# A change to a kernel

A Trainium2 kernel in raw Bass. Each change is traced through the code before it is run; then its result is given, and at the end why.

## The inputs

From the reference program:

~~~python
kernel_name = 'mk_sandwich_d4_jaxref_r8_8b810b'
~~~

The reference program's inputs, by name, type and shape:

~~~text
L0_attn_x: float32 [8, 256, 128]
L0_attn_W_in: float32 [128, 416]
L0_attn_conv_k: float32 [4, 1, 160]
L0_attn_theta: float32 [1, 1, 32, 4, 8]
L0_attn_decay_slopes: float32 [28]
L0_attn_anchor_slopes: float32 [4]
L0_attn_score_scale: float32 [32]
L0_attn_W_re: float32 [4, 4]
L0_attn_W_im: float32 [4, 4]
L0_attn_norm_scale: float32 [8]
L0_attn_W_out: float32 [128, 128]
L0_ffn_w1: float32 [8, 512, 128]
L0_ffn_w2: float32 [8, 128, 256]
L0_ffn_router_w: float32 [8, 128]
L1_attn_Wqkv: float32 [384, 128]
L1_attn_bqkv: float32 [384]
L1_attn_Wout: float32 [128, 128]
L1_attn_bout: float32 [128]
L1_ffn_Wr: float32 [8, 128]
L1_ffn_W1: float32 [8, 128, 512]
L1_ffn_b1: float32 [8, 512]
L1_ffn_W2: float32 [8, 512, 128]
L1_ffn_b2: float32 [8, 128]
L2_attn_W_attn: float32 [128, 384]
L2_attn_W_proj: float32 [128, 128]
L2_ffn_ln1_weight: float32 [128]
L2_ffn_ln1_bias: float32 [128]
L2_ffn_ln2_weight: float32 [128]
L2_ffn_ln2_bias: float32 [128]
L2_ffn_qkv_weight: float32 [192, 128]
L2_ffn_proj_weight: float32 [128, 128]
L2_ffn_router_weight: float32 [128, 8]
L2_ffn_moe_w1: float32 [8, 128, 256]
L2_ffn_moe_w2: float32 [8, 256, 128]
L3_attn_Wc_down: float32 [128, 64]
L3_attn_Wq_up: float32 [64, 128]
L3_attn_Wkv_up: float32 [64, 16]
L3_attn_Wc_proj: float32 [128, 128]
L3_ffn_w_gate: float32 [16, 128]
L3_ffn_w1_e: float32 [16, 64, 128]
L3_ffn_w3_e: float32 [16, 64, 128]
L3_ffn_w2_e: float32 [16, 128, 64]
L3_ffn_w1_s: float32 [128, 128]
L3_ffn_w3_s: float32 [128, 128]
L3_ffn_w2_s: float32 [128, 128]
~~~

## The kernel

This version passes the check below. Parts that the changes do not touch are left out, as marked.

~~~python
from contextlib import ExitStack
import numpy as np
import concourse.bass as bass
from concourse import mybir
ALU = mybir.AluOpType
ACT = mybir.ActivationFunctionType
AX = mybir.AxisListType
F32 = mybir.dt.float32
BF16 = mybir.dt.bfloat16
POOL_GROUPS = 3
P = 128
NB, L = 8, 256
T = L // P
D = 128
EPS = 1e-5
(L0_ATTN, L0_FFN, L1_ATTN, L1_FFN, L2_ATTN, L2_FFN, L3_ATTN, L3_FFN) = range(8)
RUN = tuple(range(8))
# ... lines 18 to 25 stand in the diff
SM_SCALE = 1.0 / float(np.sqrt(np.float32(HD)))
PARTS = 7 * HD
AUG = 3
# ... lines 29 to 39 left out
class Pack:
    def __init__(self, fields):
        self.at, n = {}, 0
        for name, width in fields:
            self.at[name] = (n, width)
# ... lines 45 to 54 stand in the diff
    "l2a": Pack([("wqkv", 3 * D), ("wout", D)]),
    "l2f": Pack([("ln1w", 1), ("ln1b", 1), ("ln2w", 1), ("ln2b", 1), ("qkv", 192), ("proj", D),
# ... lines 57 to 62 left out
def block_program(nc, x, packs, packs_bf, out):
    ctx = ExitStack()
    with ctx:
        def sb(name, shape, dt=F32):
            return ctx.enter_context(nc.sbuf_tensor(name, shape, dt))
        def sem(name):
            return ctx.enter_context(nc.semaphore(name))
        W = {n: sb("w_" + n, [P, pk.width]) for n, pk in PACKS.items()}
        W["cbf"] = sb("w_cbf", [P, PACKS_BF["cbf"].width], BF16)
        def w(pack, name):
            a, n = (PACKS.get(pack) or PACKS_BF[pack]).at[name]
            return W[pack][:, a:a + n]
# ... lines 75 to 81 stand in the diff
        tn = sb("tn", [P, T, D])
        mhalf = sb("mhalf", [P, T])
        eps = sb("eps", [P, T])
        warm_t = sb("warm_t", [P, 1])
# ... lines 86 to 104 stand in the diff
        VA = sb("VA", [P, T, NH, VW])
# ... lines 106 to 113 stand in the diff
        VAs = (VA[:], flat2[:, T * NH * VW:2 * T * NH * VW].rearrange("p (t a w) -> p t a w", t=T, a=NH))
        vfs = (vf[:], cb_flat[:, 4 * 384:4 * 384 + T * NH * HD].rearrange("p (n d) -> p n d", d=HD))
# ... lines 116 to 121 stand in the diff
        latT = sb("latT", [64, L])
        cbf_f = PT[:].rearrange("p a b -> p (a b)")
# ... lines 124 to 127 left out
        lg, ex = sb("lg", [P, T, E16]), sb("ex", [P, T, E16])
# ... lines 129 to 135 left out
        mbf, cum = sb("mbf", [P, T, E8], BF16), sb("cum", [P, E8], BF16)
# ... lines 137 to 146 left out
        ao, aoT = sb("ao", [P, T * NH, HD]), sb("aoT", [P, L])
        PS = ctx.enter_context(nc.psum_tensor("PS", [P, 8, 512], F32))
# ... lines 149 to 154 stand in the diff
        ROUTE_AT = {L0_FFN: 3, L1_FFN: 2, L3_FFN: 1}
        EXP_AT = {L0_FFN: 4, L1_FFN: 1, L3_FFN: 1}
        x_rest = sem("x_rest")
        x_in, w_in, wb_in, st_out = sem("x_in"), {n: sem("in_" + n) for n in PACKS}, sem("in_cbf"), sem("st_out")
        consts, cbf_ready, second_sets = sem("consts"), sem("cbf_ready"), sem("second_sets")
        pool_turn, dve_turn = sem("pool_turn"), sem("dve_turn")
# ... lines 161 to 168 stand in the diff
        FF = {l: {n: sem(f"f{l}_{n}") for n in ("gate ge gx g y o oc " + own).split()}
              for l, own in ((L0_FFN, "hn sg"), (L1_FFN, "hn"), (L2_FFN, "c rk"), (L3_FFN, "hn sg cn c cT"))}
        m_ld, m_kp, m_vp = sem("m_ld"), sem("m_kp"), sem("m_vp")
        m_xst, m_xrs, m_st, m_rs, m_n1, m_tr, m_n1T, m_qkv, m_sc, m_ex, m_ao, m_aT, m_aTs, m_y = (
            sem("m_" + n) for n in "xst xrs st rs n1 tr n1T qkv sc ex ao aT aTs y".split())
        run = RUN
        order = {l: n for n, l in enumerate(run)}
        head0, k = {}, 0
# ... lines 177 to 181 left out
        tail0, k = {}, 0
# ... lines 183 to 186 left out
        res0 = {l: NB * n for n, l in enumerate([a for a in run if a in (L0_ATTN, L1_ATTN, L2_ATTN, L3_ATTN)])}
        AHEAD = 3
        FIRST_HALF = {L1_ATTN: 2, L3_ATTN: 2}
        COPIES = {L1_ATTN: 4, L2_ATTN: 4, L3_ATTN: 3}
        LOADS = {L1_ATTN: 2, L2_ATTN: 2, L3_ATTN: 1}
        KEY_HEADS = {L1_ATTN: NH, L2_ATTN: NH, L3_ATTN: 1}
# ... lines 193 to 205 left out
        def split_keys(engine, l):
            nk = KEY_HEADS[l]
            kn = slice(0, T * NH, NH) if nk == 1 else slice(0, T * NH)
            cur, dst = kf[:, 0:T * nk], KS[:].rearrange("p n (s d) -> p n s d", d=HD)[:, kn]
# ... lines 210 to 251 left out
        def _(sp):
            xt = x.rearrange("b (t p) d -> p (b t) d", p=P)
            first = 2 * T
# ... lines 255 to 265 left out
            sp.dma_start(yt[:, early_tiles:, :], X[:, early_tiles:, :]).then_inc(st_out, 16)
            sp.wait_ge(st_out, 32)
        @block.gpsimd
        def _(pool):
# ... lines 270 to 276 left out
            def tail_rstd(count):
                rstd(tl_stat, tl_rstd, count, tmv, tve, trs)
            pool.memset(mhalf[:], -0.5)
            pool.memset(eps[:], EPS)
# ... lines 281 to 287 stand in the diff
            pool.memset(KC[:], 0.0)
# ... lines 289 to 295 stand in the diff
            for l in run:
                if own_head(l):
                    head_rstd(head0[l] + 1)
                if l in (L1_ATTN, L3_ATTN):
                    a, nk = AT[l], KEY_HEADS[l]
                    def values_for(u, par):
# ... lines 302 to 304 left out
                        pool.sem_inc(pool_turn, 1)
# ... lines 306 to 352 left out
                if l == L2_FFN:
                    def inner_rstd(u):
                        rstd(m_st, m_rs, u + 1, nmv, nve, nrs)
                    def products(u):
                        mine = range(T * NG - POOL_GROUPS, T * NG)
                        pool.wait_ge(m_ld, u + 1)
                        for n in mine:
                            ins = key_products(pool, u, n)
                        ins.then_inc(m_kp, 1)
                        pool.wait_ge(m_ex, u + 1)
                        for n in mine:
                            ins = value_products(pool, u, n)
                        ins.then_inc(m_vp, 1)
# ... lines 366 to 378 left out
                if l in FF:
                    head_rstd(head0[l] + 2)
                    if l == L0_FFN:
                        pool.wait_ge(x_done, 1 + tail0[l])
# ... lines 383 to 387 left out
                    with pool.Fori(0, NB - 1) as i:
                        tail_rstd(i + (tail0[l] + 1))
# ... lines 390 to 407 stand in the diff
            def warm(func):
                act.drain()
                act.activation(warm_t[:], one_c[:], func)
            def head_copy(l, count, plain=False):
                act.wait_ge(hd_tr, count)
                if l == L2_FFN and not plain:
                    act.activation(hT[:], TR, ACT.Identity, scale=w("l2f", "ln2w"),
                                   bias=w("l2f", "ln2b")).then_inc(hd_hT, 1)
                else:
                    act.activation(hT[:], TR, ACT.Copy).then_inc(hd_hT, 1)
            act.wait_ge(consts, 1)
            for l in run:
                if own_head(l):
# ... lines 421 to 477 stand in the diff
                    def latent(u):
                        act.wait_ge(a["lat"], u + 1)
                        act.activation(latT[:], PS[0:64, 7, 0:L], ACT.Copy).then_inc(a["lats"], 1)
                    def parts_copy(u, n, dst, bank=7):
                        act.wait_ge(a["tr"], u * ntr + (n + 1))
                        act.activation(dst, PSB[:, bank, 0:dst.shape[1] * L].rearrange("p (a b) -> p a b", b=L),
                                       ACT.Copy).then_inc(a["kq"], 1)
                    def maxima_copy(u, k, par):
                        act.wait_ge(a["mtr"], u * 2 + (k + 1))
                        act.activation(QTs[par][:, k * half:(k + 1) * half, :],
                                       PSB[:, 7, :].rearrange("p (a b) -> p a b", b=L), ACT.Copy).then_inc(a["mev"], 1)
                    def outputs(u):
                        act.wait_ge(a["pv"], u * QUADS + QUADS)
                        act.activation(OT, PS[:, 4:6, :].rearrange("p a b -> p (a b)"), ACT.Copy).then_inc(a["ot"], 1)
# ... lines 492 to 494 left out
                    def weigh(u, hh):
# ... lines 496 to 498 left out
                        act.activation(P8[:, hh % 8, 0:width], PS[:, hh % 2, 0:width], ACT.Exp,
                                       scale=SM_SCALE).then_inc(a["pt"], 1)
# ... lines 501 to 621 left out
                else:
# ... lines 623 to 634 left out
                    with act.Fori(0, NB) as i:
                        for c in range(n_chunks):
# ... lines 637 to 641 left out
                            else:
                                act.wait_ge(f["o"], i * n_chunks + (c + 1))
                                for b in range(2):
                                    j = 2 * c + b
                                    ins = act.activation(y[:, c % 2, b * L:(b + 1) * L],
                                                         PS[:, 2 * (c % 2), b * L:(b + 1) * L], func,
                                                         bias=w("l1f", "b1")[:, j:j + 1])
# ... lines 649 to 666 left out
        def _(pe):
            ident = w("const", "ident")
            identb = w("cbf", "ident")
            def head_transpose(l, i):
                pe.wait_ge(hd_h, i + (head0[l] + 2))
                for t in range(T):
                    ins = pe.transpose(TR[:, t * P:(t + 1) * P], h[:, t, :], ident)
                ins.then_inc(hd_tr, 1)
            pe.wait_ge(w_in["const"], 16)
            pe.sem_inc(x_done, 1)
            for l in run:
                if own_head(l):
                    pe.wait_ge(hd_h, head0[l] + 1)
                    if head0[l]:
                        pe.wait_ge(hd_hT, head0[l])
# ... lines 682 to 686 left out
                if order[l]:
                    pe.wait_ge(x_done, 1 + tail0[l])
                def unit_ready(i):
                    pe.wait_ge(hd_hT, i + (head0[l] + 1))
                def y_free(i):
                    pe.wait_ge(x_done, i + (tail0[l] + 1))
# ... lines 693 to 743 stand in the diff
                    causal = l == L3_ATTN
                    ntr, half, rows = COPIES[l], NH // 4, PARTS + AUG
# ... lines 746 to 749 left out
                    def project_down(u):
                        pe.matmul(PS[0:64, 7, 0:L], w(name, "down"), hT[:], start=True, stop=True).then_inc(a["lat"], 1)
# ... lines 752 to 790 left out
                    def step(i, k, par, for_maximum, u, hh, upar):
                        first = isinstance(i, int) and i == -1
# ... lines 793 to 846 left out
                    def project_out(u):
                        pe.wait_ge(a["oTs"], u + 1)
                        for t in range(T):
                            ins = pe.matmul(Y[:, t, :], oT[:, t * P:(t + 1) * P], w(name, "wout"), start=True, stop=True)
                        ins.then_inc(y_ready, 1)
# ... lines 852 to 1003 left out
                    def project_out(u):
                        pe.wait_ge(a["oTs"], u + 1)
                        for t in range(T):
                            ins = pe.matmul(Y[:, t, :], oT[:, t * P:(t + 1) * P], w(name, "wout"), start=True, stop=True)
                        ins.then_inc(y_ready, 1)
# ... lines 1009 to 1244 left out
        def _(dve):
            def head_stats(src, u):
                for t in range(T):
                    dve.bn_stats(hst[:, t, :], src[:, bass.ds(u * T + t, 1), :].rearrange("p a b -> p (a b)"))
                dve.drain()
                for t in range(T):
                    ins = dve.bn_aggr(hmv[:, t, :], hst[:, t, :])
                ins.then_inc(hd_stat, 1)
            def head_norm(src, u, count):
                dve.wait_ge(hd_tr, count - 1)
                dve.wait_ge(hd_rstd, count)
                for t in range(T):
                    ins = dve.tensor_scalar(h[:, t, :], src[:, bass.ds(u * T + t, 1), :].rearrange("p a b -> p (a b)"),
                                            hmv[:, t, 0:1], hrs[:, t:t + 1], ALU.subtract, ALU.mult)
                ins.then_inc(hd_h, 1)
            def tail_stats(src):
                for t in range(T):
                    dve.bn_stats(tst[:, t, :], src[:, t, :])
                dve.drain()
                for t in range(T):
                    ins = dve.bn_aggr(tmv[:, t, :], tst[:, t, :])
                ins.then_inc(tl_stat, 1)
            def tail_add(l, i, src):
                dve.wait_ge(tl_rstd, i + (tail0[l] + 1))
                for t in range(T):
                    dve.tensor_scalar(tn[:, t, :], src[:, t, :], tmv[:, t, 0:1], trs[:, t:t + 1],
                                      ALU.subtract, ALU.mult)
                dve.drain()
                dve.tensor_tensor(X[:, bass.ds(i * T, T), :], X[:, bass.ds(i * T, T), :], tn[:], ALU.add)\
                   .then_inc(x_done, 1)
                dve.drain()
            def tail(l, i, src):
                tail_stats(src)
                tail_add(l, i, src)
# ... lines 1279 to 1320 left out
            for l in run:
# ... lines 1322 to 1331 left out
                if order[l] == 0:
                    dve.wait_ge(x_rest, 16)
                    dve.wait_ge(wb_in, 16)
# ... lines 1335 to 1346 stand in the diff
                    dve.tensor_tensor(wtmp[:, 1, :], w("l0a", "wq_re"), coef[:, 1, :], ALU.mult)
# ... lines 1348 to 1420 stand in the diff
                    ntr, nk, half = COPIES[l], KEY_HEADS[l], NH // 4
                    nm = 2 if l == L1_ATTN else 3
                    result = acc if l == L1_ATTN else Y
# ... lines 1424 to 1429 left out
                    def load_qkv(u, t, par, bank=7):
                        dve.wait_ge(a["qkv"], u * LOADS[l] + (t + 1))
                        at = 0
                        for dst, width in ((qf[:], D), (kf[:], nk * HD), (vfs[par], nk * HD)):
                            flat = dst.rearrange("p n d -> p (n d)")
# ... lines 1435 to 1548 left out
                    def weights(u, p):
                        dve.wait_ge(a["pn"], u * (NH // 2) + (p + 1))
                        dve.scalar_tensor_tensor(PN[p], PN[p], 2.0, PN[p], ALU.is_le, ALU.mult)
                        dve.wait_ge(a["pt"], u * (NH // 2) + (p + 1))
                        dve.scalar_tensor_tensor(PG[p], PG[p], 0.01, PG[p], ALU.add, ALU.mult).then_inc(a["m"], 1)
# ... lines 1554 to 1806 left out
                    def gated(u, c):
                        cols = L if l == L3_FFN and c == 0 else 2 * L
                        dve.wait_ge(f["sg"], u * n_chunks + (c + 1))
                        dve.wait_ge(f["o"], u * n_chunks + (2 if l == L3_FFN and c == 0 else c + 1))
                        ins = dve.tensor_tensor(y[:, c % 2, 0:cols], sg[:, c % 2, 0:cols],
                                                PS[:, 2 * (c % 2) + 1, 0:cols], ALU.mult)
                        if l == L3_FFN and c > 0:
                            dve.drain()
                            dve.wait_ge(f["cT"], u * 4 + c)
                            ins = dve.tensor_tensor(y[:, c % 2, :], y[:, c % 2, :], PS[:, 4 + c % 2, :], ALU.mult)
                        ins.then_inc(f["y"], 1)
# ... lines 1818 to 1888 left out
def _pack(fields, parts):
    out = []
    for name, width in fields.at.items():
        a = np.asarray(parts[name])
        a = a.reshape(1 if a.size == width[1] else a.shape[0], width[1])
        if a.shape[0] == 1:
            a = np.broadcast_to(a, (P, width[1]))
        if a.shape[0] < P:
# ... lines 1897 to 1909 stand in the diff
                             np.where(r[:, None] > r[None, :], NEG, 0.0)], axis=1)
    cbf = _pack(PACKS_BF["cbf"], dict(ident=np.eye(P), mask_q=mask_q, mask_k=mask_k,
                                      before=(r[:, None] < r[None, :]).astype(np.float32), ones=np.ones((P, P))))
    return const, cbf
def kernel(**inputs):
    import concourse.bacc as _bacc
    from concourse.bass_utils import run_bass_kernel_spmd as _run
    v = {k: np.asarray(a) for k, a in inputs.items()}
# ... lines 1918 to 1924 stand in the diff
    const, cbf = _constants()
# ... lines 1926 to 1938 stand in the diff
        "l1a": _pack(PACKS["l1a"], dict(
            wqkv=heads(v["L1_attn_Wqkv"]).T, bqkv=heads(v["L1_attn_bqkv"]).reshape(1, -1), wout=v["L1_attn_Wout"].T,
# ... lines 1941 to 1950 left out
        "l3a": _pack(PACKS["l3a"], dict(
            down=v["L3_attn_Wc_down"], up=np.concatenate([v["L3_attn_Wq_up"], v["L3_attn_Wkv_up"]], axis=1),
            wout=v["L3_attn_Wc_proj"])),
# ... lines 1954 to 1965 left out
~~~

## The check

Each version is built for the chip and then run in the instruction-level simulator with its race detector on. The run must end, and the outputs must be finite and agree with the reference within bounds. A version can fail by a data race, a semaphore race, a deadlock, NaN or inf, wrong values, a read of memory that it has not written, or a refusal by the build. The simulator fills memory that was never written with NaN and refuses most reads of bytes that still belong to an earlier tile.

## Change 1, to the kernel above

~~~diff
--- before.py
+++ after.py
@@ -18,8 +18,11 @@
 KCH, HC, NM = 32, 4, 8
 KQ = 4
 TAPS = 4
-CHUNK_M = 2
-CHUNKS = NM // CHUNK_M
+REP = KCH // KQ
+QH = KQ * HC
+CHUNKS = 4
+HALF_M = NM // 2
+CONV = D + KCH
 MAGIC = float(1.5 * 2 ** 23)
 TWO_PI_LOW = 6.283185
 NH, HD = 16, 8
@@ -45,10 +48,10 @@
             n += width
         self.width = n
 PACKS = {
-    "const": Pack([("ident", P), ("rank8", 64), ("rank16", 256), ("rank4", 16), ("decay_pos", L)]),
-    "l0a": Pack([("wk", D), ("ws", D), ("wq_re", P), ("wq_im", P), ("wout", D), ("conv_k", TAPS * D),
-                 ("conv_s", TAPS * D), ("norm_re", P), ("norm_im", P), ("diag_re", P), ("diag_im", P),
-                 ("theta", NM), ("slope", 1), ("score", 1)]),
+    "const": Pack([("ident", P), ("rank8", 64), ("rank16", 256), ("rank4", 16), ("decay_pos", T * KCH), ("tri", P),
+                   ("ones", P)]),
+    "l0a": Pack([("wks", CONV), ("wq_re", P), ("wq_im", P), ("wout", D), ("conv", TAPS * CONV), ("norm_re", P),
+                 ("norm_im", P), ("diag_re", P), ("diag_im", P), ("theta", NM * P), ("slope", KCH), ("score", KCH)]),
     "l0f": Pack([("router", E8), ("w1", E8 * 2 * F8), ("w2", E8 * 2 * D)]),
     "l1a": Pack([("wqkv", 3 * D), ("bqkv", 3 * D), ("wout", D), ("bout", D)]),
     "l1f": Pack([("router", E8), ("w1", FD1), ("b1", 4), ("w2", 4 * D), ("b2", D)]),
@@ -75,7 +78,8 @@
         X = sb("X", [P, NB * T, D])
         H1 = sb("H1", [P, NB * T, D])
         h = sb("h", [P, T, D])
-        hT = sb("hT", [P, L])
+        hT_padded = sb("hT_padded", [P, TAPS + L])
+        hT = hT_padded[:, TAPS:TAPS + L]
         hN = sb("hN", [P, L])
         hst, hmv, hve, hrs = (sb("hst", [P, T, 6]), sb("hmv", [P, T, 2]), sb("hve", [P, T]), sb("hrs", [P, T]))
         tst, tmv, tve, trs = (sb("tst", [P, T, 6]), sb("tmv", [P, T, 2]), sb("tve", [P, T]), sb("trs", [P, T]))
@@ -86,19 +90,17 @@
         half_pi = sb("half_pi", [P, 1])
         one_c = sb("one_c", [P, 1])
         hundredth = sb("hundredth", [P, 1])
-        wkc, wsc = sb("wkc", [P, TAPS, D]), sb("wsc", [P, TAPS, D])
+        wcv = sb("wcv", [P, TAPS, CONV])
         wab = sb("wab", [P, 2, P])
         wtmp = sb("wtmp", [P, 2, P])
         coef = sb("coef", [P, 2, P])
         wA, wB = sb("wA", [P, NM, D]), sb("wB", [P, NM, D])
-        slope = sb("slope", [P, 4])
-        logw = sb("logw", [P, L])
-        theta = sb("theta", [P, NM])
-        carry = sb("carry", [P, CHUNK_M, L])
-        la, pw, den = sb("la", [P, L]), sb("pw", [P, L]), sb("den", [P, L])
-        inv, arg, yT = sb("inv", [P, L]), sb("arg", [P, L]), sb("yT", [P, L])
-        cb = sb("cb", [P, CHUNKS, CHUNK_M, L])
-        sbuf = sb("sbuf", [P, CHUNKS, CHUNK_M, L])
+        slope = sb("slope", [P, 4, KCH])
+        logw, la, inv = sb("logw", [P, T * KCH]), sb("la", [P, T * KCH]), sb("inv", [P, T * KCH])
+        pws = (sb("pw0", [P, T, D]), sb("pw1", [P, T, D]))
+        arg, ya, yT = sb("arg", [P, T, D]), sb("ya", [P, T, D]), sb("yT", [P, L])
+        cb = sb("cb", [P, CHUNKS, 512])
+        sbuf = sb("sbuf", [P, CHUNKS, 512])
         qf, kf, vf = (sb("qf", [P, T * NH, HD]), sb("kf", [P, T * NH, HD]), sb("vf", [P, T * NH, HD]))
         QS, KS = sb("QS", [P, T * NH, SLOT], BF16), sb("KS", [P, T * NH, SLOT], BF16)
         QT, KT = sb("QT", [P, NH // 2, L], BF16), sb("KT", [P, NH // 2, L], BF16)
@@ -106,8 +108,8 @@
         mx = sb("mx", [P, NH, 3])
         PT = sb("PT", [P, 4, 2 * L])
         P8 = W["l0f"][:, 0:8 * 2 * L].rearrange("p (h c) -> p h c", h=8)
-        cb_flat = cb[:].rearrange("p c m t -> p (c m t)")
-        flat2 = sbuf[:].rearrange("p c m t -> p (c m t)")
+        cb_flat = cb[:].rearrange("p c n -> p (c n)")
+        flat2 = sbuf[:].rearrange("p c n -> p (c n)")
         turned = lambda b: b[:].rearrange("p m d -> p (m d)").bitcast(BF16).rearrange("p (b q) -> p b q", q=L)
         QTs, KTs = (QT[:], turned(wA)), (KT[:], turned(wB))
         QSs = (QS[:], flat2[:, 0:T * NH * SLOT // 2].bitcast(BF16).rearrange("p (n s) -> p n s", s=SLOT))
@@ -116,6 +118,13 @@
         PN = [W["l0f"][:, 768 * n:768 * (n + 1)] for n in range(NH // 2)]
         PG = [room[:, 768 * n:768 * (n + 1)] for room in
               (cb_flat, W["l0a"], PT[:].rearrange("p a b -> p (a b)"), H1[:].rearrange("p a b -> p (a b)")) for n in range(2)]
+        theta = wA[:].rearrange("p m d -> p (m d)")
+        factors = (qf[:].rearrange("p n d -> p (n d)"), kf[:].rearrange("p n d -> p (n d)"))
+        flat_h1 = H1[:].rearrange("p n d -> p (n d)")
+        by_angle = lambda b: b.rearrange("p (r m a) -> p r m a", r=REP, m=HALF_M)
+        over_angles = lambda b: b.rearrange("p (r a) -> p r a", r=REP).unsqueeze(2).to_broadcast([P, REP, HALF_M, QH])
+        def product(c, g):
+            return (cb, sbuf)[g][:, c] if c >= 2 else flat_h1[:, (2 * c + g) * 512:(2 * c + g + 1) * 512]
         rsum = sb("rsum", [P, T, NH])
         osb = sb("osb", [P, T, D])
         oT = sb("oT", [P, L])
@@ -149,6 +158,8 @@
         PSB = PS[:].bitcast(BF16)
         Y = PS[:, 6, 0:L].rearrange("p (t d) -> p t d", t=T)
         TR = PS[:, 7, 0:L]
+        KV = PS[:, 0, 0:T * CONV].rearrange("p (t c) -> p t c", t=T)
+        DEN = PS[:, 6, 0:T * KCH]
         GATES = {l: PS[:, b, o:o + T * E16].rearrange("p (t e) -> p t e", t=T)
                  for l, b, o in ((L0_FFN, 6, 0), (L1_FFN, 4, 0), (L2_FFN, 6, 0), (L3_FFN, 7, L))}
         HEAD_AT = {L0_FFN: 2, L1_FFN: 1, L3_FFN: 1}
@@ -161,8 +172,8 @@
         hd_stat, hd_rstd, hd_h, hd_tr, hd_hT = (sem("hd_" + n) for n in ("stat", "rstd", "h", "tr", "hT"))
         tl_stat, tl_rstd = sem("tl_stat"), sem("tl_rstd")
         y_ready, x_done = sem("y_ready"), sem("x_done")
-        a_w, a_soft, a_z, a_lg, a_p, a_u, a_red, a_trig, a_pp, a_ab, a_pr, a_sum, a_arg, a_yT = (
-            sem("a_" + n) for n in "w soft z lg p u red trig pp ab pr sum arg yT".split())
+        a_w, a_soft, a_z, a_lg, a_p, a_red, a_trig, a_pp, a_cum, a_pr, a_sum, a_arg, a_sil, a_ty, a_yT = (
+            sem("a_" + n) for n in "w soft z lg p red trig pp cum pr sum arg sil ty yT".split())
         AT = {l: {n: sem(f"t{l}_{n}") for n in (own + " qkv tr m st pt pv ot otr o oT oTs").split()}
               for l, own in ((L1_ATTN, "ld ks qs kq va s mx mtr mev"), (L2_ATTN, "ld ks qs kq va pn"),
                              (L3_ATTN, "ld ks qs kq va s mx mtr mev lat lats"))}
@@ -281,7 +292,7 @@
             pool.memset(half_pi[:], float(np.pi / 2))
             pool.memset(one_c[:], 1.0)
             pool.memset(hundredth[:], 0.01)
-            pool.memset(carry[:], 1.0)
+            pool.memset(hT_padded[:, 0:TAPS], 0.0)
             pool.memset(QS[:], 0.0)
             pool.memset(KS[:], 0.0)
             pool.memset(VA[:], 0.0)
@@ -289,7 +300,6 @@
             pool.memset(VC[:], 0.0)
             pool.memset(cum[:], 0.0)
             pool.drain()
-            pool.memset(carry[:, :, 0:1], 0.0)
             pool.memset(KS[:, :, PARTS:PARTS + AUG], -1.0)
             pool.memset(VA[:, :, :, HD:HD + 1], 1.0)
             pool.drain().then_inc(consts, 1)
@@ -390,18 +400,24 @@
                         head_rstd(i + (head0[l] + 3))
                     tail_rstd(NB + tail0[l])
                     continue
-                with pool.Fori(0, NB) as i:
-                    if l == L0_ATTN:
+                if l == L0_ATTN:
+                    for i in range(NB):
+                        pw = pws[i % 2]
                         for c in range(CHUNKS):
                             pool.wait_ge(a_trig, i * CHUNKS + (c + 1))
                             if c == 0:
                                 pool.wait_ge(a_p, i + 1)
                             for b in (cb, sbuf):
-                                ins = pool.tensor_tensor(b[:, c], b[:, c],
-                                                         pw[:].unsqueeze(1).to_broadcast([P, CHUNK_M, L]), ALU.mult)
+                                ins = pool.tensor_tensor(by_angle(b[:, c]), by_angle(b[:, c]),
+                                                         over_angles(pw[:, c // 2]), ALU.mult)
                             ins.then_inc(a_pp, 1)
-                            if c == 1:
+                            if c == 0:
                                 head_rstd(i + (head0[l] + 2))
+                            if c == 1 and i:
+                                tail_rstd(i + tail0[l])
+                    tail_rstd(NB + tail0[l])
+                    continue
+                with pool.Fori(0, NB) as i:
                     tail_rstd(i + (tail0[l] + 1))
         @block.scalar
         def _(act):
@@ -421,57 +437,57 @@
                     head_copy(l, head0[l] + 1, plain=True)
                 if l == L0_ATTN:
                     act.wait_ge(w_in["l0a"], 16)
-                    act.activation(slope[:, 0:1], w("l0a", "slope"), ACT.Abs)
+                    act.activation(slope[:, 0], w("l0a", "slope"), ACT.Abs)
                     act.drain()
-                    act.activation(slope[:, 1:2], slope[:, 0:1], ACT.Exp, scale=-1.0)
+                    act.activation(slope[:, 1], slope[:, 0], ACT.Exp, scale=-1.0)
                     act.drain()
-                    act.activation(slope[:, 2:3], slope[:, 1:2], ACT.Ln, bias=one_c[:], scale=1.0)
-                    act.activation(slope[:, 3:4], w("l0a", "slope"), ACT.Relu)
+                    act.activation(slope[:, 2], slope[:, 1], ACT.Ln, bias=one_c[:], scale=1.0)
+                    act.activation(slope[:, 3], w("l0a", "slope"), ACT.Relu)
                     act.drain().then_inc(a_soft, 1)
-                    act.wait_ge(a_w, 1)
-                    act.sem_inc(a_sum, CHUNKS)
-                    warm(ACT.Silu)
-                    def turns(u, c):
-                        act.wait_ge(a_sum, u * CHUNKS + (c + 1))
-                        for m in range(CHUNK_M):
-                            j = c * CHUNK_M + m
-                            ins = act.activation(cb[:, c, m], PS[:, 0, 0:L], ACT.Identity, scale=theta[:, j:j + 1])
-                        ins.then_inc(a_u, 1)
                     def trig(u, c):
                         act.wait_ge(a_red, u * CHUNKS + (c + 1))
                         act.activation(cb[:, c], sbuf[:, c], ACT.Abs)
                         act.drain()
                         act.activation(cb[:, c], cb[:, c], ACT.Sin, scale=-TWO_PI_LOW, bias=half_pi[:])
                         act.activation(sbuf[:, c], sbuf[:, c], ACT.Sin, scale=-TWO_PI_LOW).then_inc(a_trig, 1)
-                    def first_turns(u):
+                    def factors_copy(u, t):
                         act.wait_ge(a_z, u + 1)
-                        turns(u, 0)
-                        turns(u, 1)
+                        if u:
+                            act.wait_ge(a_pr, (u - 1) * CHUNKS + (2 * t + 2))
+                        act.activation(factors[t], PS[:, 1, t * L:(t + 1) * L], ACT.Copy)
                     def weights(u):
                         act.wait_ge(a_lg, u + 1)
-                        act.activation(pw[:], la[:], ACT.Exp).then_inc(a_p, 1)
-                    def unit(i, more):
-                        trig(i, 0)
-                        turns(i, 2)
+                        if u > 1:
+                            act.wait_ge(a_pp, (u - 1) * CHUNKS)
+                        act.activation(pws[u % 2][:].rearrange("p t (k h) -> p (t k) h", h=HC),
+                                       la[:].unsqueeze(2).to_broadcast([P, T * KCH, HC]), ACT.Exp).then_inc(a_p, 1)
+                    def gated(u):
+                        act.wait_ge(a_arg, u + 1)
+                        act.activation(ya[:], arg[:], ACT.Silu).then_inc(a_sil, 1)
+                    def gated_copy(u):
+                        act.wait_ge(a_ty, u + 1)
+                        act.activation(yT[:], TR, ACT.Copy).then_inc(a_yT, 1)
+                    weights(0)
+                    warm(ACT.Silu)
+                    factors_copy(0, 0)
+                    trig(0, 0)
+                    for i in range(NB):
+                        if i:
+                            gated(i - 1)
                         trig(i, 1)
-                        turns(i, 3)
+                        if i:
+                            gated_copy(i - 1)
+                        factors_copy(i, 1)
                         trig(i, 2)
+                        head_copy(l, i + (head0[l] + 2))
                         trig(i, 3)
-                        head_copy(l, i + (head0[l] + 2))
-                        if more:
-                            first_turns(i + 1)
-                        act.wait_ge(a_arg, i + 1)
-                        act.activation(yT[:], arg[:], ACT.Silu).then_inc(a_yT, 1)
-                        if more:
-                            act.wait_ge(a_pp, i * CHUNKS + CHUNKS)
+                        if i < NB - 1:
                             weights(i + 1)
                             warm(ACT.Silu)
-                    first_turns(0)
-                    weights(0)
-                    warm(ACT.Silu)
-                    with act.Fori(0, NB - 1) as i:
-                        unit(i, True)
-                    unit(NB - 1, False)
+                            factors_copy(i + 1, 0)
+                            trig(i + 1, 0)
+                    gated(NB - 1)
+                    gated_copy(NB - 1)
                 elif l in (L1_ATTN, L3_ATTN):
                     a = AT[l]
                     width, ntr, half = (2 * L if l == L1_ATTN else 384), COPIES[l], NH // 4
@@ -693,51 +709,77 @@
                 if l == L0_ATTN:
                     pe.wait_ge(w_in["l0a"], 16)
                     pe.wait_ge(a_w, 1)
-                    pe.sem_inc(a_pr, 2)
+                    tri, ones = w("const", "tri"), w("const", "ones")
                     def convolve(u):
                         pe.wait_ge(hd_hT, u + (head0[l] + 1))
-                        for dst, wt in ((PS[:, 0, 0:L], wkc), (PS[:, 7, L:2 * L], wsc)):
-                            for j in range(TAPS - 1, -1, -1):
-                                back = TAPS - 1 - j
-                                ins = pe.matmul(dst[:, back:L], wt[:, j, :], hT[:, 0:L - back],
-                                                start=back == 0, stop=back == TAPS - 1)
+                        if u:
+                            pe.wait_ge(a_red, u * CHUNKS)
+                            pe.wait_ge(a_trig, (u - 1) * CHUNKS + 3)
+                        for t in range(T):
+                            for back in range(TAPS):
+                                at = TAPS + t * P - back
+                                pe.matmul(KV[:, t, :], hT_padded[:, at:at + P], wcv[:, TAPS - 1 - back, :],
+                                          start=back == 0, stop=back == TAPS - 1)
+                            ins = pe.matmul(PS[:, 1, t * L:(t + 1) * L], hT[:, t * P:(t + 1) * P],
+                                            wab[:].rearrange("p g n -> p (g n)"), start=True, stop=True)
                         ins.then_inc(a_z, 1)
-                    def factors(u, c):
+                    def cumulate(u, c):
+                        n = u * CHUNKS + c
+                        pe.wait_ge(a_pp, n + 1)
+                        if n > 1:
+                            pe.wait_ge(a_pr, n - 1)
+                        for g, b in enumerate((cb, sbuf)):
+                            dst = PS[:, 2 + 2 * (c % 2) + g, :]
+                            if c >= 2:
+                                pe.matmul(dst, ones, b[:, c - 2], start=True, stop=False)
+                            ins = pe.matmul(dst, tri, b[:, c], start=c < 2, stop=True)
+                        ins.then_inc(a_cum, 1)
+                    def denominators(u):
+                        y_free(u)
+                        first, second = (pws[u % 2][:, t].rearrange("p (k h) -> p k h", h=HC)[:, :, 0] for t in range(T))
+                        pe.matmul(DEN[:, 0:KCH], tri, first, start=True, stop=True)
+                        pe.matmul(DEN[:, KCH:2 * KCH], ones, first, start=True, stop=False)
+                        pe.matmul(DEN[:, KCH:2 * KCH], tri, second, start=False, stop=True)
+                    def sums(u, c):
                         pe.wait_ge(a_pr, u * CHUNKS + (c + 1))
-                        for g, wt in ((0, wA), (1, wB)):
-                            for m in range(CHUNK_M):
-                                ins = pe.matmul(PS[:, 1 + 2 * (c % 2) + g, m * L:(m + 1) * L],
-                                                wt[:, c * CHUNK_M + m, :], hT[:], start=True, stop=True)
-                        ins.then_inc(a_ab, 1)
-                    def sums(u, c):
-                        pe.wait_ge(a_pr, u * CHUNKS + (c + 3))
-                        for b in (cb, sbuf):
-                            for m in range(CHUNK_M):
-                                first = c == 0 and m == 0 and b is cb
-                                last = c == CHUNKS - 1 and m == CHUNK_M - 1 and b is sbuf
-                                ins = pe.matmul(PS[:, 5, 0:L], ident, b[:, c, m], start=first, stop=last)
+                        if c == 2:
+                            pe.wait_ge(hd_hT, u + (head0[l] + 2))
+                        for g in range(2):
+                            of = by_angle(product(c, g))
+                            for m in range(0, HALF_M, 2):
+                                ins = pe.matmul(PS[:, 6 + c // 2, L:2 * L], ident, of[:, :, m:m + 2, :],
+                                                start=c % 2 + g + m == 0, stop=c % 2 + g + m == 2 + HALF_M - 2)
                         ins.then_inc(a_sum, 1)
-                    def unit(i, more):
-                        factors(i, 0)
-                        factors(i, 1)
-                        sums(i, 0)
-                        factors(i, 2)
-                        sums(i, 1)
-                        factors(i, 3)
-                        head_transpose(l, i)
-                        if more:
-                            convolve(i + 1)
-                        sums(i, 2)
-                        sums(i, 3)
-                        pe.wait_ge(a_yT, i + 1)
-                        y_free(i)
+                    def gated_transpose(u):
+                        pe.wait_ge(a_sil, u + 1)
+                        for t in range(T):
+                            ins = pe.transpose(TR[:, t * P:(t + 1) * P], ya[:, t, :], ident)
+                        ins.then_inc(a_ty, 1)
+                    def project_out(u):
+                        pe.wait_ge(a_yT, u + 1)
+                        y_free(u)
                         for t in range(T):
                             ins = pe.matmul(Y[:, t, :], yT[:, t * P:(t + 1) * P], w("l0a", "wout"), start=True, stop=True)
                         ins.then_inc(y_ready, 1)
                     convolve(0)
-                    with pe.Fori(0, NB - 1) as i:
-                        unit(i, True)
-                    unit(NB - 1, False)
+                    for i in range(NB):
+                        cumulate(i, 0)
+                        if i:
+                            gated_transpose(i - 1)
+                            project_out(i - 1)
+                        cumulate(i, 1)
+                        head_transpose(l, i)
+                        denominators(i)
+                        sums(i, 0)
+                        if i < NB - 1:
+                            convolve(i + 1)
+                        cumulate(i, 2)
+                        sums(i, 1)
+                        cumulate(i, 3)
+                        sums(i, 2)
+                        sums(i, 3)
+                    gated_transpose(NB - 1)
+                    project_out(NB - 1)
                 elif l in (L1_ATTN, L3_ATTN):
                     a = AT[l]
                     name = {L1_ATTN: "l1a", L3_ATTN: "l3a"}[l]
@@ -1335,12 +1377,13 @@
                     dve.tensor_copy(W["cbf"][:], cbf_f[:, 0:PACKS_BF["cbf"].width]).then_inc(cbf_ready, 1)
                 if l == L0_ATTN:
                     dve.wait_ge(w_in["l0a"], 16)
-                    for dst, wt, cv in ((wkc, "wk", "conv_k"), (wsc, "ws", "conv_s")):
-                        dve.tensor_tensor(dst[:], w("l0a", wt).unsqueeze(1).to_broadcast([P, TAPS, D]),
-                                          w("l0a", cv).rearrange("p (j d) -> p j d", j=TAPS), ALU.mult)
+                    dve.tensor_tensor(wcv[:], w("l0a", "wks").unsqueeze(1).to_broadcast([P, TAPS, CONV]),
+                                      w("l0a", "conv").rearrange("p (j d) -> p j d", j=TAPS), ALU.mult)
                     dve.tensor_tensor(coef[:, 0, :], w("l0a", "norm_re"), w("l0a", "diag_re"), ALU.mult)
                     dve.tensor_tensor(coef[:, 1, :], w("l0a", "norm_im"), w("l0a", "diag_im"), ALU.mult)
                     dve.drain()
+                    dve.tensor_tensor(wcv[:, :, D:CONV], wcv[:, :, D:CONV],
+                                      w("l0a", "score").unsqueeze(1).to_broadcast([P, TAPS, KCH]), ALU.mult)
                     dve.tensor_tensor(wab[:, 0, :], w("l0a", "wq_re"), coef[:, 0, :], ALU.mult)
                     dve.tensor_tensor(wab[:, 1, :], w("l0a", "wq_im"), coef[:, 0, :], ALU.mult)
                     dve.tensor_tensor(wtmp[:, 0, :], w("l0a", "wq_im"), coef[:, 1, :], ALU.mult)
@@ -1348,73 +1391,78 @@
                     dve.drain()
                     dve.tensor_tensor(wab[:, 0, :], wab[:, 0, :], wtmp[:, 0, :], ALU.subtract)
                     dve.tensor_tensor(wab[:, 1, :], wab[:, 1, :], wtmp[:, 1, :], ALU.add)
+                    dve.drain().then_inc(a_w, 1)
+                    dve.tensor_scalar(theta, w("l0a", "theta"), float(1.0 / (2 * np.pi)), None, ALU.mult)
+                    dve.wait_ge(a_soft, 1)
+                    dve.tensor_tensor(slope[:, 0], slope[:, 2], slope[:, 3], ALU.add)
                     dve.drain()
-                    rep = KCH // KQ
-                    for g, dst in ((0, wA), (1, wB)):
-                        for m in range(NM):
-                            dve.tensor_copy(
-                                dst[:, m, :].rearrange("p (q r h) -> p q r h", q=KQ, r=rep),
-                                wab[:, g, :].rearrange("p (q a h m) -> p q a h m", q=KQ, a=1, h=HC)[:, :, :, :, m]
-                                .to_broadcast([P, KQ, rep, HC]))
-                    dve.tensor_scalar(theta[:], w("l0a", "theta"), float(1.0 / (2 * np.pi)), None, ALU.mult)
-                    dve.wait_ge(a_soft, 1)
-                    dve.tensor_tensor(slope[:, 0:1], slope[:, 2:3], slope[:, 3:4], ALU.add)
+                    dve.tensor_tensor(logw[:].rearrange("p (t k) -> p t k", t=T),
+                                      w("const", "decay_pos").rearrange("p (t k) -> p t k", t=T),
+                                      slope[:, 0].unsqueeze(1).to_broadcast([P, T, KCH]), ALU.mult)
                     dve.drain()
-                    dve.tensor_scalar(logw[:], w("const", "decay_pos"), slope[:, 0:1], None, ALU.mult)
-                    dve.drain().then_inc(a_w, 1)
                     def exponents(u):
                         dve.wait_ge(a_z, u + 1)
-                        dve.tensor_scalar(la[:], PS[:, 7, L:2 * L], w("l0a", "score"), 20.0, ALU.mult, ALU.min)
-                        dve.drain()
-                        dve.scalar_tensor_tensor(la[:], la[:], -20.0, logw[:], ALU.max, ALU.add).then_inc(a_lg, 1)
-                    def reduce_turns(u, c):
-                        dve.wait_ge(a_u, u * CHUNKS + (c + 1))
-                        dve.tensor_scalar(sbuf[:, c], cb[:, c], MAGIC, None, ALU.add)
-                        dve.drain()
-                        dve.scalar_tensor_tensor(sbuf[:, c], sbuf[:, c], MAGIC, cb[:, c],
-                                                 ALU.subtract, ALU.subtract).then_inc(a_red, 1)
-                    def cumulate(u, c):
-                        dve.wait_ge(a_pp, u * CHUNKS + (c + 1))
-                        cf = carry[:].rearrange("p m t -> p (m t)")
-                        for b in (cb, sbuf):
-                            flat = b[:, c].rearrange("p m t -> p (m t)")
-                            dve.tensor_tensor_scan(flat, cf, flat, 0.0, ALU.mult, ALU.add)
-                        dve.drain()
-                        dve.wait_ge(a_ab, u * CHUNKS + (c + 1))
-                        for g, b in ((0, cb), (1, sbuf)):
-                            flat = b[:, c].rearrange("p m t -> p (m t)")
-                            ins = dve.tensor_tensor(flat, flat, PS[:, 1 + 2 * (c % 2) + g, :], ALU.mult)
+                        lat = la[:].rearrange("p (t k) -> p t k", t=T)
+                        dve.tensor_scalar(lat, KV[:, :, D:CONV], 20.0, -20.0, ALU.min, ALU.max)
+                        dve.drain()
+                        dve.tensor_tensor(la[:], la[:], logw[:], ALU.add).then_inc(a_lg, 1)
+                    def turns(u, c):
+                        t, half = c // 2, c % 2
+                        dve.tensor_tensor(by_angle(cb[:, c]), over_angles(KV[:, t, 0:D]),
+                                          by_angle(theta[:, half * 512:(half + 1) * 512]), ALU.mult)
+                        dve.drain()
+                        dve.tensor_scalar(sbuf[:, c], cb[:, c], MAGIC, MAGIC, ALU.add, ALU.subtract)
+                        dve.drain()
+                        dve.tensor_tensor(sbuf[:, c], sbuf[:, c], cb[:, c], ALU.subtract).then_inc(a_red, 1)
+                    def products(u, c):
+                        t, half, rest = c // 2, c % 2, HALF_M * QH
+                        dve.wait_ge(a_cum, u * CHUNKS + (c + 1))
+                        for g in range(2):
+                            by_rep = lambda b: b.rearrange("p (r n) -> p r n", r=REP)
+                            of = factors[t][:, (2 * g + half) * rest:(2 * g + half + 1) * rest]
+                            ins = dve.tensor_tensor(by_rep(product(c, g)), by_rep(PS[:, 2 + 2 * (c % 2) + g, :]),
+                                                    of.unsqueeze(1).to_broadcast([P, REP, rest]), ALU.mult)
                         ins.then_inc(a_pr, 1)
-                    def unit(i, nxt, more):
-                        head_stats(X, nxt)
-                        reduce_turns(i, 2)
-                        cumulate(i, 0)
-                        reduce_turns(i, 3)
-                        cumulate(i, 1)
-                        head_norm(X, nxt, i + (head0[l] + 2))
-                        dve.wait_ge(a_p, i + 1)
-                        dve.tensor_tensor_scan(den[:], one_c[:].to_broadcast([P, L]), pw[:], 0.0, ALU.mult, ALU.add)
-                        dve.drain()
-                        dve.tensor_scalar(den[:], den[:], 1e-4, None, ALU.max)
-                        dve.drain()
-                        dve.reciprocal(inv[:], den[:])
-                        cumulate(i, 2)
-                        cumulate(i, 3)
-                        if more:
+                    def inverses():
+                        dve.tensor_scalar(inv[:], DEN, 1e-4, None, ALU.max)
+                        dve.drain()
+                        dve.reciprocal(inv[:], inv[:])
+                    def arguments(u):
+                        dve.wait_ge(a_sum, u * CHUNKS + CHUNKS)
+                        halves = PS[:, 6:8, L:2 * L].rearrange("p t (r m a) -> p t r m a", r=REP, m=2)
+                        dve.tensor_tensor(arg[:].rearrange("p t (r a) -> p t r a", r=REP), halves[:, :, :, 0, :],
+                                          halves[:, :, :, 1, :], ALU.add)
+                        dve.drain()
+                        by_key = arg[:].rearrange("p t (k h) -> p (t k) h", h=HC)
+                        dve.tensor_tensor(by_key, by_key, inv[:].unsqueeze(2).to_broadcast([P, T * KCH, HC]), ALU.mult)\
+                           .then_inc(a_arg, 1)
+                    head_stats(X, 1)
+                    exponents(0)
+                    turns(0, 0)
+                    turns(0, 1)
+                    for i in range(NB):
+                        turns(i, 2)
+                        head_norm(X, (i + 1) % NB, i + (head0[l] + 2))
+                        products(i, 0)
+                        if i:
+                            dve.wait_ge(y_ready, i + res0[l])
+                            tail_stats(Y)
+                        turns(i, 3)
+                        if i:
+                            tail_add(l, i - 1, Y)
+                        products(i, 1)
+                        products(i, 2)
+                        if i < NB - 1:
                             exponents(i + 1)
-                            reduce_turns(i + 1, 0)
-                        dve.wait_ge(a_sum, i * CHUNKS + 2 * CHUNKS)
-                        dve.tensor_tensor(arg[:], inv[:], PS[:, 5, 0:L], ALU.mult).then_inc(a_arg, 1)
-                        if more:
-                            reduce_turns(i + 1, 1)
-                        dve.wait_ge(y_ready, i + (res0[l] + 1))
-                        tail(l, i, Y)
-                    exponents(0)
-                    reduce_turns(0, 0)
-                    reduce_turns(0, 1)
-                    with dve.Fori(0, NB - 1) as i:
-                        unit(i, i + 1, True)
-                    unit(NB - 1, 0, False)
+                            turns(i + 1, 0)
+                        products(i, 3)
+                        if i < NB - 1:
+                            head_stats(X, (i + 2) % NB)
+                            turns(i + 1, 1)
+                        inverses()
+                        arguments(i)
+                    dve.wait_ge(y_ready, NB + res0[l])
+                    tail(l, NB - 1, Y)
                 elif l in (L1_ATTN, L3_ATTN):
                     a = AT[l]
                     name = {L1_ATTN: "l1a", L3_ATTN: "l3a"}[l]
@@ -1897,13 +1945,17 @@
             a = np.concatenate([a, np.zeros((P - a.shape[0], width[1]), a.dtype)])
         out.append(a)
     return np.ascontiguousarray(np.concatenate(out, axis=1), dtype=np.float32)
+def _by_rep(a, width):
+    return np.moveaxis(a.reshape(a.shape[:-1] + (KQ, REP, width)), -3, -2).reshape(a.shape)
 def _constants():
     r = np.arange(P)
     t = np.arange(L)
     lower = lambda n: (np.arange(n)[None, :] < np.arange(n)[:, None]).astype(np.float32).reshape(1, -1)
-    pos = np.where((np.repeat(np.arange(KCH), HC) < KCH - HC)[:, None], -(L - 1 - t)[None, :], -t[None, :])
+    tokens = t.reshape(T, P).T[:, :, None]
+    pos = _by_rep(np.where(np.arange(KCH) < KCH - HC, -(L - 1 - tokens), -tokens), 1)
     const = _pack(PACKS["const"], dict(ident=np.eye(P), rank8=lower(E8), rank16=lower(E16), rank4=lower(NG),
-                                       decay_pos=pos))
+                                       decay_pos=pos, tri=(r[:, None] <= r[None, :]).astype(np.float32),
+                                       ones=np.ones((P, P))))
     later = np.where(r[None, :] > r[:, None], NEG, 0.0)
     mask_q = np.concatenate([later, np.zeros((P, P)), later], axis=1)
     mask_k = np.concatenate([np.where(r[:, None] > t[None, :], NEG, 0.0),
@@ -1918,7 +1970,10 @@
     W_in = v["L0_attn_W_in"]
     wq = W_in[:, D + KCH:].reshape(D, KQ, HC, NM, 2)
     conv = v["L0_attn_conv_k"][:, 0, :]
-    over_q = lambda a: np.broadcast_to(a.reshape(1, 1, HC, 1), (1, KQ, HC, NM)).reshape(1, -1)
+    over_q = lambda a: np.broadcast_to(a.reshape(1, 1, 1, HC), (1, NM, KQ, HC)).reshape(1, -1)
+    both = lambda a: np.concatenate([_by_rep(a[:, :D], HC), _by_rep(a[:, D:D + KCH], 1)], axis=1)
+    wq = wq.transpose(0, 3, 1, 2, 4).reshape(D, P, 2)
+    theta = v["L0_attn_theta"].reshape(KQ, REP, HC, 2, HALF_M).transpose(3, 1, 4, 0, 2)
     norm = v["L0_attn_norm_scale"]
     heads = lambda a: np.ascontiguousarray(a.reshape(NH, 3, HD, -1).transpose(1, 0, 2, 3)).reshape(3 * D, -1)
     halves = lambda a: a.reshape(-1, 2, P, D).transpose(2, 0, 1, 3).reshape(P, -1)
@@ -1926,13 +1981,12 @@
     arrays = {
         "x": np.ascontiguousarray(v["L0_attn_x"]), "const": const, "cbf": cbf,
         "l0a": _pack(PACKS["l0a"], dict(
-            wk=W_in[:, :D], ws=np.repeat(W_in[:, D:D + KCH], HC, axis=1), wq_re=wq[..., 0], wq_im=wq[..., 1],
-            wout=v["L0_attn_W_out"], conv_k=conv[:, :D].reshape(1, -1),
-            conv_s=np.repeat(conv[:, D:], HC, axis=1).reshape(1, -1), norm_re=over_q(norm[:HC]),
-            norm_im=over_q(norm[HC:]), diag_re=over_q(np.diagonal(v["L0_attn_W_re"])),
-            diag_im=over_q(np.diagonal(v["L0_attn_W_im"])), theta=v["L0_attn_theta"].reshape(P, NM),
-            slope=np.repeat(np.concatenate([v["L0_attn_decay_slopes"], v["L0_attn_anchor_slopes"]]), HC)[:, None],
-            score=np.repeat(v["L0_attn_score_scale"], HC)[:, None])),
+            wks=both(W_in), wq_re=wq[..., 0], wq_im=wq[..., 1], wout=_by_rep(v["L0_attn_W_out"].T, HC).T,
+            conv=both(conv).reshape(1, -1), norm_re=over_q(norm[:HC]), norm_im=over_q(norm[HC:]),
+            diag_re=over_q(np.diagonal(v["L0_attn_W_re"])), diag_im=over_q(np.diagonal(v["L0_attn_W_im"])),
+            theta=theta.reshape(1, -1),
+            slope=_by_rep(np.concatenate([v["L0_attn_decay_slopes"], v["L0_attn_anchor_slopes"]])[None, :], 1),
+            score=_by_rep(v["L0_attn_score_scale"][None, :], 1))),
         "l0f": _pack(PACKS["l0f"], dict(
             router=v["L0_ffn_router_w"].T, w1=v["L0_ffn_w1"].transpose(2, 0, 1),
             w2=halves(v["L0_ffn_w2"].transpose(0, 2, 1)))),
~~~

### Trace

1. The diff, in order.
- Constants: `CHUNKS = 4`, `REP = 8`, `QH = 16`, `HALF_M = 4`, `CONV = 160`.
- Packs: `const` gains `tri` and `ones`; `l0a` is relaid.
- Buffers: `hT` becomes a slice of `hT_padded`; `wcv`, `pws`, `ya` are new; `cb` and `sbuf` become `[P, 4, 512]`; `theta` lies in `wA`, `factors` in `qf`/`kf`, early products in `H1`.
- PSUM: `KV` in bank 0, factors in bank 1, cumulations in banks 2-5, `DEN` in bank 6, sums in the upper halves of banks 6 and 7.
- Semaphores: `a_cum`, `a_sil`, `a_ty` in; `a_u`, `a_ab` out.
- Pool, scalar, PE and vector programs of layer 0 attention are rewritten as Python loops.
- Host packing is permuted by `_by_rep`.

2. Space. Old small buffers come to about 13.4 KB per partition (`wkc`/`wsc` 4096, `carry` 2048, six `[P, L]` buffers 6144, `logw` 1024). The new ones take 2560 + 512 + 768 + 2048 + 3072 = 8960. `l0a` grows from 2186 to 2784 columns (+2392 bytes), `const` by 64 columns (+256). The total falls. `H1` has 2048 columns; the largest `product` slice ends at 4*512 = 2048.

3. Padding. `at = TAPS + t * P - back` is at least 1, inside the pad. `pool.memset(hT_padded[:, 0:TAPS], 0.0)` precedes `consts`, the scalar engine waits `consts` before `hd_hT`, and PE waits `hd_hT`. Written before read.

4. Can `convolve(i+1)` overwrite bank 0 or 1 early? For i=0 it waits `a_red >= 4`, the end of `turns(0, 3)`, and `a_trig >= 3`, after `factors_copy(0, 1)` on the scalar FIFO. Both banks are free. `hT` is rewritten only after `hd_tr`, which follows the older convolution on PE.

5. Chunk buffers. `turns(i+1, 0)` writes `cb[:, 0]`, last read by `cumulate(i, 2)`; `products(i, 2)` has waited `a_cum >= 4i+3`. `turns(i+1, 1)` follows `products(i, 3)`, which waited 4i+4. `turns(i+1, 2)` follows `arguments(i)`, which waited `a_sum >= 4i+4`, so `sums(i, 2)` has finished. The `H1` products are protected by that same wait.

6. Cumulation. `cumulate` n waits `a_pr >= n - 1`, so `products` n-2 has left that bank pair. For c>=2, `ones` opens the group and `tri` closes it with `start=False`.

7. Factors. Copy (u,0) needs `a_pr >= 4(u-1)+2`, copy (u,1) needs 4(u-1)+4. The reader `products(u, 0)` is reached through `trig(u, 0)`, Pool and `a_cum`, after the copy on a strict FIFO. The slice `(2 * g + half) * 64` ends at 256, the buffer's width.

8. Bank 6 holds `Y`, `DEN` and sums. `denominators(i)` waits `y_free(i)`, so the tail of unit i-1 has read `Y`. `inverses()` has no wait of its own, but `products(i, 3)` waited for `cumulate(i, 3)`, which PE issues after `denominators` and `sums(i, 1)`; the Trainium skill's TensorE page says matmuls complete in program order. PE then writes bank 7 only. The `start=True` of `sums(i, 0)` clears bits of a closed `DEN` group, harmlessly.

9. Sums accumulate with one start at c%2+g+m = 0 and one stop at 1+1+2 = 4. Between `sums(i, 0)` and `sums(i, 1)` only banks 0-3 are written. `sums(i, 2)` opens bank 7 after `hd_hT >= i + 2`, so `TR` has been copied. `gated_transpose(i-1)` follows `a_sil`, hence the vector read; `head_transpose` follows `a_yT`.

10. Is there a cycle? In trip 1, PE `denominators(1)` waits for `tail_add(0)`. That needs Pool's `tail_rstd(1)`, after `a_trig >= 6` from `turns(1, 1)`, done in trip 0. `gated_copy(0)` needs `a_ty = 1`, after `cumulate(1, 0)`, whose inputs exist. `weights(2)` needs `a_lg = 3`, from `convolve(2)`, whose `a_red >= 8` comes from `turns(1, 3)`, before `products(1, 1)`. No cycle. In the last trip, no convolution or weights are asked for, and the epilogue supplies `y_ready` = 8.

11. `la`, `pws`, `arg`. `exponents(i+1)` follows `products(i, 0)`, which depends on `weights(i)`. `pws` of unit i-1 is reused at i+1 after `a_pp >= 4i`; its PE reader precedes `convolve(i+1)`, hence `a_lg`. `gated(i-1)` precedes `trig(i, 1)`, on which `products(i, 1)` and thus `arguments(i)` rest.

12. Operands. `products` takes one PSUM input and one SBUF input; `turns` takes `KV` and SBUF `theta`; `exponents` one PSUM input. In `arguments`: `halves = PS[:, 6:8, L:2 * L]`, then `dve.tensor_tensor(arg..., halves[:, :, :, 0, :], halves[:, :, :, 1, :], ALU.add)`. Both tensor inputs are PSUM. Does an exception apply? The Trainium skill's PSUM page allows a VectorE instruction at most one tensor input from PSUM; a second is read as zeros without an error on trn2. Neither is a pointer scalar and this is no match-value pair. Shapes `[128, 2, 8, 16]` agree, so only the placement is illegal.

13. Its consequence. The second slice holds the odd angle sums, as `sums` moves `of[:, :, m:m + 2, :]` with inner layout r, m, a. Taken as zeros, half of every argument is lost before SiLU. A build that enforces the operand rule refuses the instruction first.

14. Host layout. `_by_rep` moves (q, r) to (r, q); `theta` becomes (half, r, m, q, h), matching `by_angle`; `wout` rows, slopes and scores take the same permutation. Folding `score` into the convolution weights is linear and precedes the clamp as before.

15. Weighing. Ordering, buffer reuse, space and packing close. The one fault found is certain on every schedule: the add in `arguments` with two PSUM tensor inputs. The forecast is a refusal for an illegal operand; if no check enforces the rule, wrong values follow on a faithful model, and a model that reads both inputs would pass. The printed lines do not settle which of these the tools do.

Verdict before the run: the build refuses it (chance of passing: 42 in 100).

### Result

The version was refused by the build.

~~~text
AssertionError: tensor_tensor: in0 and in1 cannot both be in PSUM; an instruction reads at most one non-scalar input from PSUM (copy one to SBUF first)
  line 2017, in kernel: block_program(nc, aps["x"], {n: aps[n] for n in PACKS}, {"cbf": aps["cbf"]}, out)
  line 1286, in block_program: @block.vector
  line 1463, in _: arguments(i)
  line 1433, in arguments: dve.tensor_tensor(arg[:].rearrange("p t (r a) -> p t r a", r=REP), halves[:, :, :, 0, :],
~~~

## Trying a fix

Step 12 found this fault. The message's in0 and in1 are the `halves` slices 0 and 1, cut from `PS[:, 6:8, L:2 * L]`, in `arguments` at line 1433, called from line 1463. One slice has to reach SBUF first, and `arg` can hold it.

~~~diff
--- before.py
+++ after.py
@@ -1431,6 +1431,8 @@
                         dve.wait_ge(a_sum, u * CHUNKS + CHUNKS)
                         halves = PS[:, 6:8, L:2 * L].rearrange("p t (r m a) -> p t r m a", r=REP, m=2)
-                        dve.tensor_tensor(arg[:].rearrange("p t (r a) -> p t r a", r=REP), halves[:, :, :, 0, :],
-                                          halves[:, :, :, 1, :], ALU.add)
+                        by_rep_arg = arg[:].rearrange("p t (r a) -> p t r a", r=REP)
+                        dve.tensor_copy(by_rep_arg, halves[:, :, :, 0, :])
+                        dve.drain()
+                        dve.tensor_tensor(by_rep_arg, by_rep_arg, halves[:, :, :, 1, :], ALU.add)
                         dve.drain()
                         by_key = arg[:].rearrange("p t (k h) -> p (t k) h", h=HC)
~~~

The copy and the add each read one PSUM tensor, and the drain orders the add after the copy. `arg` gains no earlier exposure, because the copy still follows the `a_sum` wait, and both `halves` reads precede `a_arg`. No buffer or semaphore count changes. The in-place add uses identical indices. The remaining risk is a second fault in the large rewrite: a later operand check, a race or wrong values that the refusal hid. Chance of passing: 77 in 100.

The patched version passed the check.

The run confirms that the add was the only thing the check refused; the patched version was not run on a chip. The patch cures the fault and adds one vector copy and one drain per unit. "One slice has to reach SBUF first" is too strong: `sums` could instead move `of[:, :, m:m + 1, :]` for each m and accumulate both slices on PE, leaving `arguments` one PSUM input.

## Why change 1 failed

The deciding rule is that a VectorE instruction takes at most one tensor input from PSUM; the builder asserts it, and the Trainium skill's PSUM page gives the same limit. It is raised while the vector program is being traced, so no schedule matters. The old code had no such add: it summed all products on PE into `PS[:, 5, 0:L]`, and its `arg` instruction read `inv` from SBUF and that one PSUM operand.

The trace in hindsight. The forecast of a refusal was right, and step 12 decided it.

One sentence of step 8 is too narrow: after `cumulate(i, 3)` PE does not write "bank 7 only", since `cumulate(i + 1, 0)` may already write banks 2 and 3 before `inverses()` runs. Bank 6 is untouched by that, so the conclusion of the step stands.

The open doubt of step 15, whether the tools enforce the operand rule, is settled: the builder does. The patched version's pass shows that the simulator found no race and no deadlock in the rewrite.

To carry over. When a change gives a VectorE instruction two tensor inputs, trace both back through views and rearrangements to their memory; at most one may lie in PSUM, and two slices of one PSUM tensor already break that limit. A pointer scalar does not count towards it.
